# A change to a kernel

A Trainium2 kernel in raw Bass. Each change is traced through the code before it is run; then its result is given, and at the end why.

## The inputs

From the reference program:

~~~python
kernel_name = 'mk_lm_tower_d2_tok_ids1024_r4_63945b'
~~~

The reference program's inputs, by name, type and shape:

~~~text
x: int32 [16, 128]
L0_tok_domain_map: int32 [50257]
L0_tok_emb_table: float32 [50257, 256]
L0_tok_W_exp: float32 [8, 32, 256]
L0_tok_W_proj: float32 [8, 256, 32]
L0_attn_W_dq: float32 [128, 256]
L0_attn_W_uq: float32 [256, 128]
L0_attn_W_dkv: float32 [128, 256]
L0_attn_W_uk: float32 [256, 128]
L0_attn_W_uv: float32 [256, 128]
L0_attn_W_o: float32 [256, 256]
L0_ffn_gate_w: float32 [256, 8]
L0_ffn_gate_b: float32 [8]
L0_ffn_expert_w: float32 [8, 256, 256]
L0_ffn_expert_b: float32 [8, 256]
L1_attn_conv_w: float32 [256, 4]
L1_attn_in_w: float32 [64, 256]
L1_attn_in_b: float32 [64]
L1_attn_dt_w: float32 [16, 256]
L1_attn_dt_b: float32 [16]
L1_attn_tr_w: float32 [64, 16]
L1_attn_out_w: float32 [256, 64]
L1_attn_out_b: float32 [256]
L1_ffn_w_gate: float32 [704, 256]
L1_ffn_w_up: float32 [704, 256]
L1_ffn_w_down: float32 [256, 704]
~~~

## The kernel

This version passes the check below. Parts that the changes do not touch are left out, as marked.

~~~python
import concourse.bass as bass
from concourse import mybir
from contextlib import ExitStack
F32 = mybir.dt.float32
BF16 = mybir.dt.bfloat16
I32 = mybir.dt.int32
ALU = mybir.AluOpType
ACT = mybir.ActivationFunctionType
AX = mybir.AxisListType
SEQS = 16
T = 128
D = 256
KD = D // 128
DOMAINS = 8
EXPAND = 32
# ... lines 16 to 32 left out
PAIRS = SEQS // 2
EXPONENT_BITS = 0x7F800000
HALF_BIT = 0x00400000
MAGIC = float(2 ** 22)
# ... lines 37 to 45 left out
def tower(nc, ids, domain_map, emb_table, w_expand, w_project, w_dq, w_uqT, w_dq_rows, w_dkv,
          w_uq, w_uk, w_uv, w_oT, gate_w, gate_b, expert_w, expert_b, conv_w, in_wT, in_b, dt_wT,
          dt_b, tr_wT, out_wT, out_b, w_gate, w_up, w_down, out):
    ctx = ExitStack()
    with ctx:
        def sb(name, shape, dt=F32):
            return ctx.enter_context(nc.sbuf_tensor(name, shape, dt))
        def sem(name):
            return ctx.enter_context(nc.semaphore(name))
        def sems(name, count):
            return [sem(f"{name}{k}") for k in range(count)]
# ... lines 57 to 65 stand in the diff
        minus_half = sb("minus_half", [128, 1])
        ln_eps_col = sb("ln_eps_col", [128, 1])
        ones_row = sb("ones_row", [1, 128])
        wexp_sb = sb("wexp_sb", [128, KD, D])
        wproj_sb = sb("wproj_sb", [128, KD, D])
        wdq_sb = sb("wdq_sb", [128, KD, LATENT])
        wdkv_sb = sb("wdkv_sb", [128, KD, LATENT])
        keff_sb = sb("keff_sb", [LATENT, D])
        head_rows = sb("head_rows", [128, 8])
        of_parity = sb("of_parity", [128, 2])
# ... lines 76 to 90 left out
        wd_raw = w_raw[:, WEIGHT_PIECES - KD:, :]
        wgu_tmp = sb("wgu_tmp", [128, 2 * INNER // 128, D])
        w_tmp = wgu_tmp[:].rearrange("p k n -> p (k n)")[:, 0:INNER]
        w_mag = sb("w_mag", [128, INNER])[:]
        w_sc = sb("w_sc", [128, 3, INNER // BLOCK])
        wuqT_own = sb("wuqT_own", [128, D])
        wguT = sb("wguT", [128, KD, 2 * INNER])
        wdT = sb("wdT", [128, KI, D])
        early = wguT[:].rearrange("p k n -> p (k n)")
        wuq_sb, wuk_sb, wuv_sb = (early[:, c * D:(c + 1) * D].rearrange("p (k n) -> p k n", k=KD)
# ... lines 101 to 110 stand in the diff
        qT = sb("qT", [128, 2, KD, T])
        kT = sb("kT", [128, 2, 2, KD, T])
        v_aug = sb("v_aug", [T, 2, HEADS, GROUP])
        yT = sb("yT", [128, 2, HEADS * GROUP // 128, T])
        neg_max = sb("neg_max", [T, 2, HEADS])
        probs = sb("probs", [T, 2, HEADS, T])
        probsT = sb("probsT", [T, 2, HEADS, T])
        rsum = sb("rsum", [T, 2, HEADS])
        y_tok = sb("y_tok", [T, 2, D])
        n2_tok = sb("n2_tok", [T, 2, D])
# ... lines 121 to 135 left out
        proj_all = sb("proj_all", [STATE, T, SEQS])
        drive = sb("drive", [STATE, T, SEQS])
        gated_all = probs[0:STATE, 1].rearrange("p h q -> p (h q)").rearrange("p (t s) -> p t s", s=SEQS)
        u_now = sb("u_now", [STATE, SEQS])
# ... lines 140 to 151 left out
        psum = ctx.enter_context(nc.psum_tensor("psum", [128, 8, 512], F32))
        pq = psum[:, 0:4, :]
        pback = [psum[:, 4 + u, :] for u in (0, 1)]
        pfront = [psum[:, 6 + u, :] for u in (0, 1)]
        pgu = [psum[:, 3 * u:3 * u + 3, :].rearrange("p b n -> p (b n)") for u in (0, 1)]
        poutp, pxT = psum[:, 6, 0:D], psum[:, 6, D:2 * D]
        pdown = psum[:, 7, 0:D]
        ids_loaded = sem("ids_loaded")
        a_weights, a_rest = sem("a_weights"), sem("a_rest")
        b_weights = sem("b_weights")
        gathered = sems("gathered", 3)
        stored = sems("stored", 2)
# ... lines 164 to 170 stand in the diff
        wt_copied = sem("wt_copied")
# ... lines 172 to 178 stand in the diff
        xnT_done, nT_ready = sem("xnT_done"), sem("nT_ready")
        lat_done, lat_ready = sem("lat_done"), sem("lat_ready")
        q_done, q_ready = sem("q_done"), sem("q_ready")
        k_done, k_ready = sem("k_done"), sem("k_ready")
        v_done, v_ready = sem("v_done"), sem("v_ready")
        s_done, s_max, p_ready = sems("s_done", 4), sems("s_max", 4), sems("p_ready", 4)
        pt_done, pt_ready = sems("pt_done", 4), sems("pt_ready", 4)
        yT_ready, yT_back = sem("yT_ready"), sem("yT_back")
        y_done, y_rsum, y_scaled, h2_done = sem("y_done"), sem("y_rsum"), sem("y_scaled"), sem("h2_done")
        xn2T_done, n2T_ready = sem("xn2T_done"), sem("n2T_ready")
        gate_done, gate_max, gate_exp = sem("gate_done"), sem("gate_max"), sem("gate_exp")
        gate_step = sems("gate_step", 5)
        w_ready = sem("w_ready")
        wT_done, wT_ready, bias_done = sem("wT_done"), sem("wT_ready"), sem("bias_done")
        moe_done, moe_read = sems("moe_done", 4), sems("moe_read", 4)
        mix_step = sems("mix_step", 2)
        h3_done = sem("h3_done")
        xn3T_done, n3T_ready = sem("xn3T_done"), sem("n3T_ready")
        in_done, p_stored, dt_ready = sem("in_done"), sem("p_stored"), sem("dt_ready")
        delta_done, d_stored = sem("delta_done"), sem("d_stored")
        silu_done, u_ready = sem("silu_done"), sem("u_ready")
        w_step = sem("w_step")
        st_ready, outp_done, h4_done = sem("st_ready"), sem("outp_done"), sem("h4_done")
        qx = sems("qx", 9)
        xqT_done, xqT_ready = sem("xqT_done"), sem("xqT_ready")
        gu_done, sil_gate, hm_ready = sem("gu_done"), sem("sil_gate"), sem("hm_ready")
        qh = sems("qh", 9)
# ... lines 206 to 212 stand in the diff
            eng.wait_ge(s, value)
        def wait_apart(eng, s, value):
            if not isinstance(value, int):
                eng.wait_ge(s, 1)
            eng.wait_ge(s, value)
        def counts(eng, i):
            if isinstance(i, int):
                return 2 * i, [2 * i + 1, 2 * i + 2]
            return eng.snap(2 * i), [eng.snap(2 * i + 1), eng.snap(2 * i + 2)]
        def count(eng, i, u, ahead=0):
            return 2 * i + u + ahead + 1 if isinstance(i, int) else eng.snap(2 * i + (u + ahead + 1))
# ... lines 224 to 226 left out
        def later(eng, n, by):
            return n + by if isinstance(n, int) else eng.snap(n + by)
        def seq(tensor, i, u):
            if isinstance(i, int):
                return tensor[:, 2 * i + u, :]
            return tensor[:, bass.ds(2 * i + u, 1), :].rearrange("p s d -> p (s d)")
# ... lines 233 to 238 left out
        a_loads = [
            (wexp_sb[:], w_expand.rearrange("(k p) n -> p k n", p=128)),
            (wproj_sb[:], w_project.rearrange("(k p) n -> p k n", p=128)),
# ... lines 242 to 272 left out
        def _(sp):
# ... lines 274 to 280 left out
            sp.wait_ge(h3_done, SEQS)
            for j in range(TILES):
                sp.dma_start(by_time[:, j, :], hidden[STEPS * j:STEPS * (j + 1), :, :]).then_inc(turned[min(j, 2)], 16)
# ... lines 284 to 290 left out
        def _(pool):
            def gather(pair):
                for b in (2 * pair, 2 * pair + 1):
                    for dst, table in ((hidden[:, b, :], emb_table), (dom_i[:, b:b + 1], domain_map)):
                        pool.indirect_dma_start(
                            out=dst, out_offset=None, in_=table,
                            in_offset=bass.IndirectOffsetOnAxis(ap=ids_sb[:, b:b + 1], axis=0)
                        ).then_inc(gathered[min(pair, 2)], 16)
            pool.wait_ge(ids_loaded, 16)
            gather(0)
            pool.memset(ident[:], 1.0).then_inc(pool_set, 1)
            pool.memset(ident_bf[:], 1.0).then_inc(pool_set, 1)
# ... lines 303 to 310 stand in the diff
            pool.affine_select(out=ident_bf[:], in_=ident_bf[:], compare_op=ALU.is_equal, fill=0.0,
                               base=0, pattern=[[-1, 128]], channel_multiplier=1).then_inc(pool_set, 1)
            pool.affine_select(out=causal_bf[:], in_=causal_bf[:], compare_op=ALU.is_ge, fill=MASKED,
                               base=0, pattern=[[0, HPQ], [-1, 128]], channel_multiplier=1).then_inc(pool_set, 1)
            def rstd_of(k, u, n):
                pool.wait_ge(ln_aggr[k], n)
                pool.tensor_tensor(rstd[:, k, u, :], meanvar[:, k, u, 1:2], ln_eps_col[:],
                                   ALU.add).then_inc(ln_eps[k], 1)
# ... lines 319 to 324 stand in the diff
                first = isinstance(i, int) and i == 0
                if front:
                    if isinstance(i, int):
# ... lines 328 to 334 stand in the diff
                    gather(2)
                if front:
                    rstd_of(0, 0, fn[0])
                    rstd_of(0, 1, fn[1])
                if first:
                    gather(3)
                if back:
                    rstd_of(1, 0, n[0])
                if first:
                    gather(4)
# ... lines 345 to 352 left out
                if first:
                    gather(7)
                    pool.wait_ge(gathered[2], 64 * (PAIRS - 2))
# ... lines 356 to 361 left out
            def rescale(values, scales, dst, given, n):
                v3, d3 = (x.rearrange("p (b e) -> p b e", e=BLOCK) for x in (values, dst))
                pool.tensor_tensor(d3, v3, scales.unsqueeze(2).to_broadcast(list(v3.shape)),
                                   ALU.mult).then_inc(given, 1)
# ... lines 366 to 396 left out
        def _(pe):
            mm = nc.tensor.matmul
            pe.wait_ge(a_weights, 16 * ATTENTION_LOADS)
            for k in range(KD):
                last = mm(pfront[0][:, 0:LATENT], wuq_sb[:, k, :], wuk_sb[:, k, :],
                          start=(k == 0), stop=(k == KD - 1))
            last.then_inc(prep_pe, 1)
            for k in range(KD):
                last = mm(pback[0][:, 0:D], wuv_sb[:, k, :], woT_sb[:, k, :],
                          start=(k == 0), stop=(k == KD - 1))
            last.then_inc(prep_pe, 1)
            pe.wait_ge(prep_copied, 1)
            mm(pfront[1][:, 0:D], uk_prod[:], wdqr_sb[:], start=True, stop=True).then_inc(prep_pe, 1)
            pe.wait_ge(pool_set, CONSTANTS + 3)
            def transposes(bank, src, rows=T, chunks=KD):
                for k in range(chunks):
                    last = nc.tensor.transpose(bank[:, k * 128:k * 128 + rows], src[:, k * 128:(k + 1) * 128],
                                               ident[:])
                return last
# ... lines 416 to 421 stand in the diff
                            wait(pe, moe_read[g], before)
                        else:
                            pe.wait_ge(p_ready[g], n[0])
                    if 0 in quarters:
                        pe.wait_ge(q_ready, n[u])
                        pe.wait_ge(k_ready, n[u])
                    for j in range(HPQ):
                        for g in quarters:
                            mm(pq[:, g, j * T:(j + 1) * T], qT[g * GROUP:(g + 1) * GROUP, u, j // 2, :],
                               kT[g * GROUP:(g + 1) * GROUP, u, j % 2, j // 2, :], start=(j == 0),
                               stop=False, skip_group_check=True)
                    for g in quarters:
                        mm(pq[:, g, :], ident_bf[:], causal_bf[:].rearrange("p h q -> p (h q)"),
# ... lines 435 to 445 left out
                def attend(u, g):
# ... lines 447 to 450 left out
                    for j in range(HPQ):
                        last = mm(pback[u][j * GROUP:(j + 1) * GROUP, g * T:(g + 1) * T],
# ... lines 453 to 460 left out
                def gate_input(u):
                    if isinstance(i, int) and 2 * i + u == 0:
# ... lines 463 to 465 left out
                def gate(u):
                    pe.wait_ge(n2T_ready, n[u])
                    mm(pback[u][:, 0:EXPERTS], ones_row[:], gateb_sb[:], start=True, stop=False)
                    for k in range(KD):
                        last = mm(pback[u][:, 0:EXPERTS], n2T[:, u, k, :], gatew_sb[:, k, :],
                                  start=False, stop=(k == KD - 1))
                    last.then_inc(gate_done, 1)
                def experts(u, g):
# ... lines 474 to 479 left out
                    for k in range(KD):
                        last = mm(pq[:, g, :], n2T[:, u, k, :],
# ... lines 482 to 487 left out
                def expert_bias(u):
                    pe.wait_ge(wT_ready, n[u])
                    mm(pback[u][:, 0:D], wT[:, u, :], expb_sb[:], start=True, stop=True).then_inc(bias_done, 1)
# ... lines 491 to 493 left out
                def recurrence_inputs(u):
                    if isinstance(i, int) and 2 * i + u == 0:
# ... lines 496 to 499 left out
                    for x, (j, k) in enumerate(steps):
                        m = STATE + RANK if j == TAPS - 1 else STATE
                        last = mm(pback[u][0:m, 0:T], intap[:, j, k, 0:m], n3T[:, u, k, j:j + T],
                                  start=(x == 0), stop=(x == len(steps) - 1), skip_group_check=True)
                    last.then_inc(in_done, 1)
                def delta(u):
                    pe.wait_ge(dt_ready, n[u])
                    pe.wait_ge(p_stored, n[u])
                    mm(pback[u][0:STATE, 0:T], trw_sb[STATE:, :], dt_act[STATE:, u, :],
                       start=True, stop=True).then_inc(delta_done, 1)
                def heads(u, ready, w, x, done):
                    pe.wait_ge(ready, fn[u])
                    for c in range(KD):
                        last = mm(pfront[u][:, c * T:(c + 1) * T], w[:, c * 128:(c + 1) * 128], x,
                                  start=True, stop=True)
                    last.then_inc(done, 1)
                def values(u):
                    pe.wait_ge(k_ready, fn[u])
                    mm(pfront[u][:, 0:D], latT[:, u, 1, :], veff_sb[:], start=True, stop=True).then_inc(v_done, 1)
                def compress(u):
                    pe.wait_ge(nT_ready, fn[u])
                    for c, w in enumerate((wdq_sb, wdkv_sb)):
                        for k in range(KD):
# ... lines 523 to 548 stand in the diff
                    if job == 0:
                        pe.wait_ge(w_step, WEIGHT_STEPS * WEIGHT_PIECES)
                        pe.wait_ge(v_ready, SEQS)
                    if job > 1:
                        pe.wait_ge(wt_copied, job - 1)
                    bank = pfront[job % 2]
                    if job < GU_JOBS:
                        tiles = range(2 * job, min(2 * job + 2, GU_TILES))
                        for x, m in enumerate(tiles):
                            for k in range(KD):
                                at = (k * len(tiles) + x) * 128
                                last = nc.tensor.transpose(bank[:, at:at + 128],
                                                           wgu_raw[:, m, k * 128:(k + 1) * 128], ident[:])
                    else:
                        for x in (0, 1):
                            k = 2 * (job - GU_JOBS) + x
                            rows = min(128, INNER - 128 * k)
                            for m in range(KD):
                                at = x * D + m * 128
                                last = nc.tensor.transpose(bank[0:rows, at:at + 128],
                                                           wd_raw[:, m, k * 128:k * 128 + rows], ident[:])
                    last.then_inc(wt_pe, 1)
                if front:
                    expand(0)
                if not front:
                    weights_transposed(0)
                if back:
                    scores(1, (0, 1))
                if front:
                    expand(1)
                if not front:
                    weights_transposed(1)
                if back:
                    scores(1, (2, 3))
                    if not front:
                        weights_transposed(2)
# ... lines 585 to 608 stand in the diff
                    probs_transposed(1, 1)
                    probs_transposed(1, 2)
                    attended_transposed(0)
                    probs_transposed(1, 3)
                    attend(1, 0)
                    attend(1, 1)
                if not front:
                    weights_transposed(5)
                    weights_transposed(6)
                if front:
                    for u in (0, 1):
                        pe.wait_ge(ln_norm[0], fn[u])
                        transposes(pfront[u], n_tok[:, u, :]).then_inc(xnT_done, 1)
# ... lines 622 to 626 left out
                if not front:
                    weights_transposed(7)
                    weights_transposed(8)
# ... lines 630 to 673 left out
            pe.wait_ge(moe_read[3], SEQS)
            pe.wait_ge(d_stored, SEQS)
            pe.wait_ge(wt_copied, WEIGHT_JOBS)
            def outp(j):
# ... lines 678 to 680 left out
                mm(poutp, stT[:, j % 2, :], outw_sb[:], start=True, stop=True).then_inc(outp_done, 1)
# ... lines 682 to 685 left out
            def gate_up(j):
                u = j % 2
                pe.wait_ge(xqT_ready, j + 1)
                for c in range(3):
                    c0, c1 = c * 512, min((c + 1) * 512, 2 * INNER)
                    for k in range(KD):
                        last = mm(pgu[u][:, c0:c1], xqT[:, u, k, :], wguT[:, k, c0:c1],
# ... lines 693 to 704 left out
            def down(j):
                u = j % 2
                wait(pe, res_ready, j)
                for k in range(KI):
# ... lines 709 to 711 left out
                    last = mm(pdown, hqT[0:rows, u, k, :], wdT[0:rows, k, :],
# ... lines 713 to 731 left out
        def _(act):
            def copy(dst, src, s, **kw):
                nc.scalar.activation(dst, src, ACT.Copy, **kw).then_inc(s, 1)
            act.wait_ge(prep_pe, 1)
            copy(uk_prod[:], pfront[0][:, 0:LATENT], prep_copied)
            act.wait_ge(prep_pe, 2)
            copy(veff_sb[:], pback[0][:, 0:D], prep_copied)
            def by_chunk(dst, src):
                copy(dst.rearrange("l (c g x) -> l c g x", c=KD, x=GROUP),
# ... lines 741 to 743 left out
            by_chunk(keff_sb[:], pfront[1][:, 0:D])
            act.wait_ge(dve_set, 6)
            def body(i, front, back):
                before, n = counts(act, i) if back else (None, None)
                fbefore, fn = counts(act, i + 1) if front else (None, None)
# ... lines 749 to 757 left out
                def probs_out(u, g):
                    act.wait_ge(pt_done[g], n[u])
                    copy(probsT[:, u, HPQ * g:HPQ * (g + 1), :].rearrange("p h q -> p (h q)"),
                         pq[:, g, :], pt_ready[g])
                def gate_input(u):
                    act.wait_ge(xn2T_done, n[u])
                    copy(n2T[:, u].rearrange("p k t -> p (k t)"), pback[u][:, 0:D], n2T_ready)
# ... lines 765 to 768 left out
                def gate_transposed(u):
                    act.wait_ge(wT_done, n[u])
                    copy(wT[:, u, :], pback[u][0:EXPERTS, 0:T], wT_ready)
                def recurrence_transposed(u):
                    act.wait_ge(xn3T_done, n[u])
                    copy(n3T[:, u, :, TAPS - 1:], pback[u][:, 0:D].rearrange("p (k t) -> p k t", k=KD), n3T_ready)
# ... lines 775 to 778 left out
                def queries(u):
                    act.wait_ge(q_done, fn[u])
                    copy(qT[:, u].rearrange("p g t -> p (g t)"), pfront[u][:, 0:D], q_ready, scale=HS ** -0.5)
                def keys(u):
                    act.wait_ge(k_done, fn[u])
                    for r in (0, 1):
                        last = nc.scalar.activation(kT[:, u, r].rearrange("p g t -> p (g t)"), pfront[u][:, 0:D],
                                                    ACT.Identity, scale=of_parity[:, r:r + 1])
                    last.then_inc(k_ready, 1)
                def weights_transposed(job):
                    act.wait_ge(wt_pe, job + 1)
                    bank = pfront[job % 2]
                    if job < GU_JOBS:
                        a, b = 256 * job, min(256 * (job + 1), 2 * INNER)
                        copy(wguT[:, :, a:b], bank[:, 0:KD * (b - a)].rearrange("p (k n) -> p k n", k=KD), wt_copied)
                    else:
                        k = 2 * (job - GU_JOBS)
                        if job < WEIGHT_JOBS - 1:
                            copy(wdT[:, k:k + 2, :], bank[:, :].rearrange("p (k n) -> p k n", k=2), wt_copied)
                        else:
                            rows = INNER - 128 * (KI - 1)
                            nc.scalar.activation(wdT[:, k, :], bank[:, 0:D], ACT.Copy)
                            copy(wdT[0:rows, k + 1, :], bank[0:rows, D:2 * D], wt_copied)
# ... lines 802 to 808 stand in the diff
                    if not front:
                        weights_transposed(0)
                    exps(1, 0)
                    exps(1, 1)
                    if not front:
                        weights_transposed(1)
                    exps(1, 2)
                    exps(1, 3)
                    if not front:
                        weights_transposed(2)
                        weights_transposed(3)
                def attended(u):
                    act.wait_ge(y_done, n[u])
                    copy(yT[:, u].rearrange("p c t -> p (c t)"), pback[u][:, :], yT_ready)
# ... lines 823 to 838 stand in the diff
                        probs_out(1, g)
                    if not front:
                        weights_transposed(5)
                        weights_transposed(6)
                if front:
                    for u in (0, 1):
                        act.wait_ge(xnT_done, fn[u])
                        copy(nT[:, u].rearrange("p k t -> p (k t)"), pfront[u][:, 0:D], nT_ready)
                if back:
                    attended(1)
                    if not front:
                        weights_transposed(7)
                        weights_transposed(8)
# ... lines 852 to 876 left out
            def gated(t):
                if t == 0:
                    act.wait_ge(d_stored, SEQS)
                wait(act, u_ready, t)
                nc.scalar.activation(gated_all[:, t, :], u_now[:], ACT.Silu).then_inc(silu_done, 1)
            def x_transposed(j):
                act.wait_ge(xqT_done, j + 1)
                copy(xqT[:, j % 2].rearrange("p k t -> p (k t)"), pxT, xqT_ready)
# ... lines 885 to 896 left out
            def h_transposed(j):
                u = j % 2
                act.wait_ge(hqT_done[0], j + 1)
                copy(hqT[:, u, 0:4, :].rearrange("p k t -> p (k t)"), pgu[u][:, 0:512], hqT_ready[0])
# ... lines 901 to 903 left out
                copy(hqT[0:rows, u, KI - 1, :], pgu[u][0:rows, 640:768], hqT_ready[1])
# ... lines 905 to 938 left out
        def _(dve):
            V = nc.vector
            def fp4(k, src, tmp, size, sc, steps, n):
                s3, t3 = (x.rearrange("p (b e) -> p b e", e=BLOCK) for x in (src, tmp))
                def per_block(c):
                    return sc[:, c, :].unsqueeze(2).to_broadcast([s3.shape[0], s3.shape[1], BLOCK])
# ... lines 945 to 950 left out
                elif k == 1:
                    V.tensor_scalar(sc[:, 1, :], sc[:, 0, :], -1.0 / 6.0, -1e-12, ALU.mult,
                                    ALU.min).then_inc(steps[1], 1)
                elif k == 2:
                    V.tensor_scalar(sc[:, 0, :], sc[:, 1, :], -TIE_DOWN, None, ALU.mult).then_inc(steps[2], 1)
                elif k == 3:
                    V.reciprocal(sc[:, 2, :], sc[:, 0, :]).then_inc(steps[3], 1)
                elif k == 4:
                    V.tensor_tensor(t3, s3, per_block(2), ALU.mult).then_inc(steps[4], 1)
                elif k == 6:
                    V.scalar_tensor_tensor(out=tmp, in0=size, scalar=LEAST_SIZE, in1=tmp, op0=ALU.max,
                                           op1=ALU.add).then_inc(steps[6], 1)
# ... lines 963 to 968 stand in the diff
            V.memset(ones_row[:], 1.0).then_inc(dve_set, 1)
            dve.wait_ge(pool_set, CONSTANTS + 1)
            V.tensor_reduce(head_rows[:], ident[:].rearrange("p (h d) -> p h d", d=HS), AX.X,
                            ALU.add).then_inc(dve_set, 1)
            dve.wait_ge(dve_set, 5)
            V.tensor_reduce(of_parity[:], head_rows[:].rearrange("p (g r) -> p r g", r=2), AX.X,
                            ALU.add).then_inc(dve_set, 1)
            def taps():
                dve.wait_ge(a_rest, 16 * (len(a_loads) - ATTENTION_LOADS))
                for j in range(TAPS):
                    for k in range(KD):
                        if j == TAPS - 1:
                            last = V.scalar_tensor_tensor(out=intap[:, j, k, 0:STATE], in0=inw_sb[:, k, :],
                                                          scalar=convw_sb[:, k, j:j + 1], in1=inw_sb[:, k, :],
                                                          op0=ALU.mult, op1=ALU.add)
                        else:
# ... lines 985 to 1001 stand in the diff
            def ln_aggregate(k, u, n):
                wait_apart(dve, ln_stats[k], n)
                V.bn_aggr(meanvar[:, k, u, :], stats[:, k, u, :]).then_inc(ln_aggr[k], 1)
            def ln_stat(k, u, n, x, ready):
                ln_stats_of(k, u, n, x, ready)
                ln_aggregate(k, u, n)
            def ln_apply(k, u, n, x, dst):
                dve.wait_ge(ln_rstd[k], n)
                V.tensor_scalar(dst, x, meanvar[:, k, u, 0:1], rstd[:, k, u, :], ALU.subtract,
                                ALU.mult).then_inc(ln_norm[k], 1)
            def body(i, front, back):
                before, n = counts(dve, i) if back else (None, None)
                fbefore, fn = counts(dve, i + 1) if front else (None, None)
# ... lines 1015 to 1020 left out
                def probs_out(u, g):
                    dve.wait_ge(pt_done[g], n[u])
                    V.tensor_copy(probsT[:, u, HPQ * g:HPQ * (g + 1), :].rearrange("p h q -> p (h q)"),
                                  pq[:, g, :]).then_inc(pt_ready[g], 1)
                def attention_out(u):
# ... lines 1026 to 1029 left out
                    V.tensor_tensor(y_tok[:, u, :].rearrange("p (h d) -> p h d", h=HEADS), yv[:, :, 0:HS],
                                    rsum[:, u, :].unsqueeze(2).to_broadcast([T, HEADS, HS]),
                                    ALU.mult).then_inc(y_scaled, 1)
                    dve.wait_ge(y_scaled, n[u])
                    V.tensor_tensor(seq(hidden, i, u), seq(hidden, i, u), y_tok[:, u, :], ALU.add).then_inc(h2_done, 1)
                    ln_stat(1, u, n[u], seq(hidden, i, u), h2_done)
# ... lines 1036 to 1039 left out
                def gate_weights(u):
# ... lines 1041 to 1043 left out
                    V.tensor_scalar(g_prob[:, u, :], g_exp[:, u, :], g_small[:, u, 2:3], None,
                                    ALU.mult).then_inc(gate_step[1], 1)
                    dve.wait_ge(gate_step[1], n[u])
                    V.scalar_tensor_tensor(out=g_kept[:, u, :], in0=g_prob[:, u, :], scalar=THRESHOLD,
                                           in1=g_prob[:, u, :], op0=ALU.is_ge, op1=ALU.mult,
                                           accum_out=g_small[:, u, 3:4]).then_inc(gate_step[2], 1)
                    dve.wait_ge(gate_step[2], n[u])
                    V.scalar_tensor_tensor(out=g_small[:, u, 4:5], in0=g_small[:, u, 3:4], scalar=0.0,
                                           in1=g_small[:, u, 3:4], op0=ALU.is_equal,
# ... lines 1053 to 1056 left out
                    V.tensor_scalar(g_w[:, u, :], g_kept[:, u, :], g_small[:, u, 5:6], None,
                                    ALU.mult).then_inc(w_ready, 1)
                def mix(u):
                    chains = (acc, acc2)
                    dve.wait_ge(w_ready, n[u])
                    for g in range(QUARTERS):
# ... lines 1063 to 1065 left out
                        for x in range(EPQ):
                            a, e = chains[x], EPQ * g + x
                            p = pq[:, g, x * D:(x + 1) * D]
                            if g == 0:
                                last = V.tensor_scalar(a[:, u, :], p, g_w[:, u, e:e + 1], None, ALU.mult)
                            else:
                                last = V.scalar_tensor_tensor(out=a[:, u, :], in0=p, scalar=g_w[:, u, e:e + 1],
                                                              in1=a[:, u, :], op0=ALU.mult, op1=ALU.add)
# ... lines 1074 to 1080 left out
                    V.tensor_tensor(seq(hidden, i, u), seq(hidden, i, u), acc[:, u, :], ALU.add).then_inc(h3_done, 1)
                    ln_stat(2, u, n[u], seq(hidden, i, u), h3_done)
                def step_major(tensor, u, steps=T):
                    if isinstance(i, int):
                        return tensor[:, 0:steps, 2 * i + u]
                    return tensor[:, 0:steps, bass.ds(2 * i + u, 1)].rearrange("p t s -> p (t s)")
# ... lines 1087 to 1090 left out
                def deltas(u):
                    dve.wait_ge(delta_done, n[u])
                    dve.wait_ge(p_stored, n[u])
                    V.tensor_scalar(u_now[:, 2 * i + u:2 * i + u + 1] if isinstance(i, int) else u_now[:, bass.ds(2 * i + u, 1)],
                                    pback[u][0:STATE, 0:1], 1.0, None, ALU.mult)
                    V.tensor_tensor(step_major(drive, u, T - 1), pback[u][0:STATE, 1:T], step_major(proj_all, u, T - 1),
                                    ALU.add).then_inc(d_stored, 1)
                def values(u):
                    dve.wait_ge(v_done, fn[u])
                    V.tensor_copy(v_aug[:, u, :, 0:HS],
                                  pfront[u][:, 0:D].rearrange("p (h d) -> p h d", h=HEADS)).then_inc(v_ready, 1)
                def weights(k):
                    if isinstance(i, int):
                        return
                    raw = w_raw[:, bass.ds(i - 1, 1), :].rearrange("p c n -> p (c n)")
                    r3, t3 = (x.rearrange("p (b e) -> p b e", e=BLOCK) for x in (raw, w_tmp))
                    def per_block(c):
                        return w_sc[:, c, :].unsqueeze(2).to_broadcast([128, INNER // BLOCK, BLOCK])
                    if k == 0:
                        dve.wait_ge(b_weights, 16 * len(b_loads))
                    else:
                        dve.wait_ge(w_step, dve.snap(WEIGHT_STEPS * i + (k - WEIGHT_STEPS)))
# ... lines 1113 to 1115 left out
                    elif k == 1:
                        V.tensor_scalar(w_sc[:, 1, :], w_sc[:, 0, :], 1.0 / 6.0, 1e-12, ALU.mult,
                                        ALU.max).then_inc(w_step, 1)
                    elif k == 2:
                        V.tensor_scalar(w_sc[:, 0, :], w_sc[:, 1, :], TIE_DOWN, None, ALU.mult).then_inc(w_step, 1)
                    elif k == 3:
                        V.reciprocal(w_sc[:, 2, :], w_sc[:, 0, :]).then_inc(w_step, 1)
                    elif k == 4:
                        V.tensor_tensor(t3, r3, per_block(2), ALU.mult).then_inc(w_step, 1)
                    elif k == 5:
                        V.tensor_scalar(w_mag.bitcast(I32), w_tmp.bitcast(I32), EXPONENT_BITS, HALF_BIT,
                                        ALU.bitwise_and, ALU.bitwise_or).then_inc(w_step, 1)
                    elif k == 6:
                        V.tensor_scalar(w_mag, w_mag, 1.5, MAGIC, ALU.max, ALU.mult).then_inc(w_step, 1)
                    elif k == 7:
                        V.tensor_tensor(w_tmp, w_tmp, w_mag, ALU.add).then_inc(w_step, 1)
                    elif k == 8:
# ... lines 1133 to 1146 stand in the diff
                    expanded(0)
                if back:
                    weights(0)
                    maxima(1, (0, 1))
                if front:
                    expanded(1)
                if back:
                    maxima(1, (2, 3))
                    for g in range(3):
                        probs_out(0, g)
# ... lines 1157 to 1159 left out
                if front:
                    for u in (0, 1):
                        dve.wait_ge(proj_done, fn[u])
                        V.scalar_tensor_tensor(out=seq(hidden, i + 1, u), in0=pfront[u][:, 0:D], scalar=0.1,
                                               in1=seq(hidden, i + 1, u), op0=ALU.mult, op1=ALU.add).then_inc(h1_done, 1)
                        ln_stat(0, u, fn[u], seq(hidden, i + 1, u), h1_done)
                    for u in (0, 1):
                        ln_apply(0, u, fn[u], seq(hidden, i + 1, u), n_tok[:, u, :])
                if back:
                    attention_out(0)
                    ln_apply(1, 0, n[0], seq(hidden, i, 0), n2_tok[:, 0, :])
# ... lines 1171 to 1173 left out
                    ln_apply(1, 1, n[1], seq(hidden, i, 1), n2_tok[:, 1, :])
# ... lines 1175 to 1177 left out
                    ln_apply(2, 0, n[0], seq(hidden, i, 0), n3_tok[:, 0, :])
                    mix(1)
                    projected(0)
                    ln_apply(2, 1, n[1], seq(hidden, i, 1), n3_tok[:, 1, :])
                    for k in range(4, 9):
                        weights(k)
                    projected(1)
                if front:
                    values(0)
                if back:
                    deltas(0)
                if front:
                    values(1)
                if back:
                    deltas(1)
# ... lines 1193 to 1200 stand in the diff
                if t + 1 < T:
                    dve.wait_ge(silu_done, t + 1)
                    V.tensor_tensor(u_now[:], gated_all[:, t, :], drive[:, t, :], ALU.add).then_inc(u_ready, 1)
            def add_outp(j):
                dve.wait_ge(outp_done, j + 1)
                if j <= 2:
                    dve.wait_ge(turned[j], 16 * (TILES - 2) if j == 2 else 16)
                V.tensor_tensor(by_time[:, j, :], poutp, by_time[:, j, :], ALU.add).then_inc(h4_done, 1)
            def x_stats(j):
                ln_stats_of(3, j % 2, j + 1, by_time[:, j, :], h4_done)
# ... lines 1211 to 1220 left out
            def h_product(j):
# ... lines 1222 to 1224 left out
                V.tensor_tensor(hm[:, u, :], sil[:, u, :], pgu[u][:, INNER:2 * INNER],
                                ALU.mult).then_inc(hm_ready, 1)
# ... lines 1227 to 1332 left out
def kernel(**inputs):
# ... lines 1334 to 1338 left out
    laid = {
# ... lines 1340 to 1342 left out
        "w_expand": x["L0_tok_W_exp"].reshape(DOMAINS * EXPAND, D).T,
        "w_project": x["L0_tok_W_proj"].transpose(0, 2, 1).reshape(DOMAINS * EXPAND, D),
# ... lines 1345 to 1374 left out
    args.append(nc.dram_tensor("result", (SEQS, T, D), F32, kind="ExternalOutput").ap())
# ... lines 1376 to 1378 left out
~~~

## The check

Each version is built for the chip and then run in the instruction-level simulator with its race detector on. The run must end, and the outputs must be finite and agree with the reference within bounds. A version can fail by a data race, a semaphore race, a deadlock, NaN or inf, wrong values, a read of memory that it has not written, or a refusal by the build. The simulator fills memory that was never written with NaN and refuses most reads of bytes that still belong to an earlier tile.

## Change 1, to the kernel above

~~~diff
--- before.py
+++ after.py
@@ -57,9 +57,7 @@
         hidden = sb("hidden", [T, SEQS, D])
         ids_sb = sb("ids_sb", [T, SEQS], I32)
         dom_i = sb("dom_i", [T, SEQS], I32)
-        dom_f = sb("dom_f", [T, SEQS])
-        dom_no = sb("dom_no", [T, DOMAINS])
-        routed = sb("routed", [T, SEQS, DOMAINS])
+        dom_of = sb("dom_of", [128, KD])
         ident = sb("ident", [128, 128])
         ident_bf = sb("ident_bf", [128, 128], BF16)
         causal_bf = sb("causal_bf", [128, HPQ, 128], BF16)
@@ -101,10 +99,9 @@
                                   for c in range(3))
         wdqr_sb, wuqT_raw, wuqT_sb = early[:, 3 * D:4 * D], early[:, 4 * D:5 * D], wuqT_own[:]
         woT_sb = early[:, 5 * D:7 * D].rearrange("p (k n) -> p k n", k=KD)
-        x_tok = sb("x_tok", [T, 2, D])
-        xT = sb("xT", [128, 2, KD, T])
-        e_tok = sb("e_tok", [T, 2, D])
-        eT = sb("eT", [128, 2, KD, T])
+        x_tok = sb("x_tok", [T, 2, D + 128])
+        xT = sb("xT", [128, 2, KD + 1, T])
+        eT = sb("eT", [128, KD, 2, T])
         n_tok = sb("n_tok", [T, 2, D])
         nT = sb("nT", [128, 2, KD, T])
         latT = sb("latT", [LATENT, 2, 2, T])
@@ -164,7 +161,7 @@
         turned = sems("turned", 3)
         pool_set = sem("pool_set")
         dve_set = sem("dve_set")
-        route_step = sem("route_step")
+        domains_set = sem("domains_set")
         prep_pe = sem("prep_pe")
         prep_copied = sem("prep_copied")
         wt_pe = sem("wt_pe")
@@ -172,7 +169,6 @@
         base_copied = sem("base_copied")
         baseT_done, xT_ready = sem("baseT_done"), sem("xT_ready")
         expand_done, masked = sem("expand_done"), sem("masked")
-        maskT_done, eT_ready = sem("maskT_done"), sem("eT_ready")
         proj_done, h1_done = sem("proj_done"), sem("h1_done")
         ln_stats, ln_aggr = sems("ln_stats", 4), sems("ln_aggr", 4)
         ln_eps, ln_rstd, ln_norm = sems("ln_eps", 4), sems("ln_rstd", 4), sems("ln_norm", 4)
@@ -206,7 +202,7 @@
         hqT_done, hqT_ready = sems("hqT_done", 2), sems("hqT_ready", 2)
         down_done, res_ready = sem("down_done"), sem("res_ready")
         block = ctx.enter_context(nc.Block())
-        CONSTANTS = 5 + DOMAINS
+        CONSTANTS = 5
         def wait(eng, s, value):
             if isinstance(value, int) and value <= 0:
                 return
@@ -303,8 +299,6 @@
             pool.memset(causal_bf[:], 0.0).then_inc(pool_set, 1)
             pool.memset(minus_half[:], -0.5).then_inc(pool_set, 1)
             pool.memset(ln_eps_col[:], LN_EPS).then_inc(pool_set, 1)
-            for d in range(DOMAINS):
-                pool.memset(dom_no[:, d:d + 1], float(d)).then_inc(pool_set, 1)
             pool.wait_ge(pool_set, CONSTANTS)
             pool.affine_select(out=ident[:], in_=ident[:], compare_op=ALU.is_equal, fill=0.0, base=0,
                                pattern=[[-1, 128]], channel_multiplier=1).then_inc(pool_set, 1)
@@ -319,6 +313,8 @@
                 pool.wait_ge(ln_eps[k], n)
                 pool.tensor_tensor(rstd[:, k, u, :], rstd[:, k, u, :], minus_half[:],
                                    ALU.pow).then_inc(ln_rstd[k], 1)
+            def own_domain(i, u):
+                return dom_i[:, 2 * i + u:2 * i + u + 1] if isinstance(i, int) else dom_i[:, bass.ds(2 * i + u, 1)]
             def body(i, front, back):
                 before, n = counts(pool, i) if back else (None, None)
                 fbefore, fn = counts(pool, i + 1) if front else (None, None)
@@ -328,7 +324,8 @@
                         pool.wait_ge(gathered[i + 1], 64)
                     for u in (0, 1):
                         wait(pool, baseT_done, fbefore)
-                        pool.tensor_copy(x_tok[:, u, :], seq(hidden, i + 1, u)).then_inc(base_copied, 1)
+                        pool.tensor_copy(x_tok[:, u, D:], own_domain(i + 1, u).to_broadcast([T, 128])).then_inc(base_copied, 1)
+                        pool.tensor_copy(x_tok[:, u, 0:D], seq(hidden, i + 1, u)).then_inc(base_copied, 1)
                 if not back:
                     gather(1)
                 if first:
@@ -416,6 +413,7 @@
             def body(i, front, back):
                 before, n = counts(pe, i) if back else (None, None)
                 fbefore, fn = counts(pe, i + 1) if front else (None, None)
+                copied = [4 * (i + 1) + 2 * u + 2 if isinstance(i, int) else pe.snap(4 * i + (2 * u + 6)) for u in (0, 1)]
                 def scores(u, quarters):
                     for g in quarters:
                         if u == 0:
@@ -523,26 +521,23 @@
                             last = mm(pfront[u][:, c * T:(c + 1) * T], w[:, k, :], nT[:, u, k, :],
                                       start=(k == 0), stop=(k == KD - 1))
                     last.then_inc(lat_done, 1)
-                def expand(u):
-                    pe.wait_ge(xT_ready, fn[u])
+                def expand(c):
+                    pe.wait_ge(xT_ready, fn[1])
                     for k in range(KD):
-                        last = mm(pfront[u][:, 0:D], xT[:, u, k, :], wexp_sb[:, k, :],
+                        last = mm(pfront[c][:, 0:2 * T], wexp_sb[:, k, c * 128:(c + 1) * 128], xT[:, :, k, :],
                                   start=(k == 0), stop=(k == KD - 1))
                     last.then_inc(expand_done, 1)
-                def masked_transposed(u):
-                    pe.wait_ge(masked, fn[u])
-                    transposes(pfront[u], e_tok[:, u, :]).then_inc(maskT_done, 1)
                 def project(u):
-                    pe.wait_ge(eT_ready, fn[u])
-                    for k in range(KD):
-                        last = mm(pfront[u][:, 0:D], eT[:, u, k, :], wproj_sb[:, k, :],
-                                  start=(k == 0), stop=(k == KD - 1))
+                    pe.wait_ge(masked, fn[1])
+                    for c in range(KD):
+                        last = mm(pfront[u][:, 0:D], eT[:, c, u, :], wproj_sb[:, c, :],
+                                  start=(c == 0), stop=(c == KD - 1))
                     last.then_inc(proj_done, 1)
                 if front:
                     for u in (0, 1):
-                        pe.wait_ge(base_copied, fn[u])
+                        pe.wait_ge(base_copied, copied[u])
                         wait(pe, v_ready, later(pe, fbefore, u - 1))
-                        transposes(pfront[u], x_tok[:, u, :]).then_inc(baseT_done, 1)
+                        transposes(pfront[u], x_tok[:, u, :], chunks=KD + 1).then_inc(baseT_done, 1)
                 if back:
                     scores(0, range(QUARTERS))
                 def weights_transposed(job):
@@ -585,24 +580,18 @@
                         weights_transposed(3)
                     probs_transposed(0, 0)
                 if front:
-                    masked_transposed(0)
+                    project(0)
                 if back:
                     probs_transposed(0, 1)
                 if front:
-                    masked_transposed(1)
+                    project(1)
+                if not front:
+                    weights_transposed(4)
                 if back:
                     probs_transposed(0, 2)
                     probs_transposed(0, 3)
                     attend(0, 0)
-                if front:
-                    project(0)
-                if back:
                     attend(0, 1)
-                if front:
-                    project(1)
-                if not front:
-                    weights_transposed(4)
-                if back:
                     attend(0, 2)
                     probs_transposed(1, 0)
                     attend(0, 3)
@@ -802,7 +791,7 @@
                 if front:
                     for u in (0, 1):
                         act.wait_ge(baseT_done, fn[u])
-                        copy(xT[:, u].rearrange("p k t -> p (k t)"), pfront[u][:, 0:D], xT_ready)
+                        copy(xT[:, u].rearrange("p k t -> p (k t)"), pfront[u][:, 0:D + 128], xT_ready)
                 if back:
                     for g in range(QUARTERS):
                         exps(0, g)
@@ -823,16 +812,10 @@
                 def compressed(u):
                     act.wait_ge(lat_done, fn[u])
                     copy(latT[:, u].rearrange("p k t -> p (k t)"), pfront[u][:, 0:D], lat_ready)
-                def masked_transposed(u):
-                    act.wait_ge(maskT_done, fn[u])
-                    copy(eT[:, u].rearrange("p k t -> p (k t)"), pfront[u][:, 0:D], eT_ready)
-                if front:
-                    masked_transposed(0)
-                    masked_transposed(1)
-                if back:
-                    probs_out(0, 3)
+                if back:
                     if not front:
                         weights_transposed(4)
+                    probs_out(0, 3)
                     probs_out(1, 0)
                     attended(0)
                     for g in range(1, QUARTERS):
@@ -963,6 +946,9 @@
                 elif k == 7:
                     V.scalar_tensor_tensor(out=tmp, in0=size, scalar=LEAST_SIZE, in1=tmp, op0=ALU.max,
                                            op1=ALU.subtract).then_inc(steps[7], 1)
+            for d in range(DOMAINS):
+                k, p = divmod(d * EXPAND, 128)
+                V.memset(dom_of[p:p + EXPAND, k:k + 1], float(d)).then_inc(domains_set, 1)
             V.memset(v_aug[:], 1.0).then_inc(dve_set, 1)
             V.memset(n3T[:], 0.0).then_inc(dve_set, 1)
             V.memset(stT[:], 1.0).then_inc(dve_set, 1)
@@ -985,17 +971,6 @@
                             last = V.tensor_scalar(intap[:, j, k, 0:STATE], inw_sb[:, k, :],
                                                    convw_sb[:, k, j:j + 1], None, ALU.mult)
                 last.then_inc(dve_set, 1)
-            def route(part):
-                a, b = ((0, 2), (2, 4), (4, SEQS))[part]
-                dve.wait_ge(gathered[part], 32 * (b - a))
-                if part == 0:
-                    dve.wait_ge(pool_set, CONSTANTS)
-                V.tensor_copy(dom_f[:, a:b], dom_i[:, a:b]).then_inc(route_step, 1)
-                dve.wait_ge(route_step, 2 * part + 1)
-                V.tensor_tensor(routed[:, a:b, :], dom_f[:, a:b].unsqueeze(2).to_broadcast([T, b - a, DOMAINS]),
-                                dom_no[:].unsqueeze(1).to_broadcast([T, b - a, DOMAINS]),
-                                ALU.is_equal).then_inc(route_step, 1)
-                dve.wait_ge(route_step, 2 * part + 2)
             def ln_stats_of(k, u, n, x, ready):
                 wait_apart(dve, ready, n)
                 V.bn_stats(stats[:, k, u, :], x).then_inc(ln_stats[k], 1)
@@ -1133,14 +1108,13 @@
                         V.tensor_tensor(w_tmp, w_tmp, w_mag, ALU.subtract).then_inc(w_step, 1)
                     elif k == 9:
                         V.tensor_tensor(r3, t3, per_block(1), ALU.mult).then_inc(w_step, 1)
-                if front and isinstance(i, int) and i < 1:
-                    route(i + 1)
-                def expanded(u):
-                    dve.wait_ge(expand_done, fn[u])
-                    V.tensor_tensor(e_tok[:, u, :].rearrange("p (n e) -> p n e", n=DOMAINS),
-                                    pfront[u][:, 0:D].rearrange("p (n e) -> p n e", n=DOMAINS),
-                                    seq(routed, i + 1, u).unsqueeze(2).to_broadcast([T, DOMAINS, EXPAND]),
-                                    ALU.mult).then_inc(masked, 1)
+                def expanded(c):
+                    if isinstance(i, int):
+                        dve.wait_ge(domains_set, DOMAINS)
+                    dve.wait_ge(expand_done, fn[c])
+                    V.scalar_tensor_tensor(out=eT[:, c, :, :], in0=xT[:, :, KD, :], scalar=dom_of[:, c:c + 1],
+                                           in1=pfront[c][:, 0:2 * T].rearrange("p (u t) -> p u t", u=2),
+                                           op0=ALU.is_equal, op1=ALU.mult).then_inc(masked, 1)
                 if back:
                     maxima(0, range(QUARTERS))
                 if front:
@@ -1193,8 +1167,6 @@
                     weights(9)
                 if not back:
                     taps()
-                if isinstance(i, int) and i == 0:
-                    route(2)
             over_pairs(dve, body)
             dve.wait_ge(d_stored, SEQS)
             def advance(t):
~~~

### Trace

1. The hunks in order, effects only.
 - Buffers: `dom_f`, `dom_no`, `routed` and `e_tok` go. `dom_of [128,KD]` comes. `x_tok` becomes `[T,2,384]`, `xT` `[128,2,3,T]`, `eT` `[128,KD,2,T]`.
 - Semaphores: `route_step`, `maskT_done`, `eT_ready` go; `domains_set` comes. `CONSTANTS` goes from 13 to 5.
 - Pool: eight `dom_no` memsets go. `own_domain` comes. Two copies into `x_tok` per sequence now increment `base_copied`.
 - PE: `copied` thresholds, three-chunk transposes, `expand(c)` over both sequences, `project(u)` from `eT[:, c, u, :]`, no masked transpose, `project` and `weights_transposed(4)` moved earlier.
 - ACT: 384-column copy to `xT`, masked copies gone, `weights_transposed(4)` ahead of `probs_out(0,3)`.
 - DVE: eight `dom_of` memsets, `route` and its calls gone, `expanded(c)` as one `scalar_tensor_tensor`.

2. Space. Per partition the removals are 64+32+512+2048 = 2656 bytes. The additions are 1024 (`x_tok`) + 1024 (`xT`) + 8 = 2056 bytes. The total shrinks.

3. `pool_set`. The remaining memsets are `ident`, `ident_bf`, `causal_bf`, `minus_half`, `ln_eps_col`: 5. Three `affine_select`s bring 8. DVE waits `CONSTANTS + 1` = 6, when `ident` is selected; PE waits 8. All thresholds are reachable. `dve_set` is untouched, because the new memsets count on `domains_set`.

4. `dom_of`. `divmod(d*32,128)` gives (0,0),(0,32),(0,64),(0,96),(1,0)...(1,96). All 128 rows of both columns are written, at partition starts 0/32/64/96. Readers wait `domains_set` >= 8 when `i` is an int; the first body (i=-1) does so, and the loop bodies follow on the same queue. No read precedes the writes.

5. Does removing `route` lose the only wait on the gathers? DVE used to wait `gathered[part]`. Pool has `pool.wait_ge(gathered[i + 1], 64)` for i=-1 and 0, with 4 DMAs x 16 = 64, both `hidden` and `dom_i` included. In body 0 it has `pool.wait_ge(gathered[2], 64 * (PAIRS - 2))` = 384, six pairs x 64. So `dom_i` has landed before the Pool copy reads it. DVE first touches `hidden` of pair i+1 after `proj_done`, which follows `masked`, `expand_done`, `xT_ready`, `baseT_done`, `base_copied` and hence Pool's wait. The order survives by that chain.

6. Pool copies. `own_domain(i+1,u)` is `[T,1]` int32 broadcast to 128 fp32 columns; Pool works in SBUF only, so the operands are legal, and 0..7 is exact. The two copies write columns 256:384 and 0:256, disjoint. Each u gives +2: after pair 0 the counts are 2 and 4; pair 1 gives 6, 8. `copied` at i=-1 is 2, 4; at i=0 it is 6, 8; dynamic i=3: 4*3+6 = 18 and 20, against 4*4+2 = 18 and 20. They agree. Overwriting `x_tok` waits `baseT_done` >= 2(i+1), both transposes of the earlier pair.

7. Transposes. Chunks at columns 0, 128, 256 of bank 6+u, ending at 384 x 4 = 1536 bytes, inside 2 KiB. The third chunk has row t constant at domain(t), so its transpose has domain(t) in column t on every partition. ACT copies `pfront[u][:, 0:D + 128]`, 384 values, into `xT[:, u]`, also 3*128. Shapes match.

8. The write into bank 6 or 7 for the next pair waits `v_ready` >= fbefore-1 or fbefore. For i=0 these are 1 and 2: `values(0)` and `values(1)` of pair 0 have read their bank. For i=-1 both waits vanish. Then bank 7 was last used by the preparatory product that ACT copies to `keff_sb`, and no printed PE wait covers that read. That pair of accesses is the same before and after. Now PE needs `base_copied` >= 4 instead of 2, and a third transpose stands before it. Against that, eight tiny Pool memsets are gone; the gather of pair 0 was issued before them and its completion is still awaited. The change opens no new access here; a small doubt stays.

9. `expand(c)`. `wexp_sb[:, k, c*128:(c+1)*128]` is `[128,128]` stationary; `xT[:, :, k, :]` is `[128,2,128]` moving, 256 columns with a step of 384 between u. Output is 256 fp32 columns, one bank. Element counts agree, though the output is 2-D and the moving operand 3-D; the Trainium skill does not say whether a builder demands equal ranks. The instruction itself takes patterns of several dims. Result: partition p, column (u,t) = expansion column c*128+p. The wait `xT_ready >= fn[1]` means both banks were copied out, since ACT is strict FIFO and both increments are its own.

10. `expanded(c)`. in0 is SBUF `[128,2,128]`, in1 is PSUM rearranged to `[128,2,128]`, the scalar is fp32 `[128,1]`. Only one tensor comes from PSUM, as the Trainium skill's PSUM page requires, and only one tensor from SBUF, so no two-quadrant case. `(domain(t) == dom_of[p,c]) * value` keeps rows of the token's own domain: row c*128+p belongs to domain (c*128+p)/32. That is what the memsets hold.

11. `project(u)`. The wait `masked >= fn[1]` covers both chunks, needed since each chunk mixes both sequences, and it frees banks 6 and 7 from DVE reads. `eT[:, c, u, :]` is `[128,T]` and `wproj_sb[:, c, :]` holds rows c*128+p. The sum over c gives `[T,D]` for sequence u. Correct against `w_project` reshaped to `(DOMAINS*EXPAND, D)`.

12. Reuse of `xT` and `eT`. ACT rewrites `xT` after `baseT_done` of the next pair; PE by then has waited `masked >= fn[1]`, so DVE's read of the domain plane and PE's expands are over. DVE rewrites `eT` after having waited `proj_done` for both u. Neither overlaps.

13. Can the new PE order lock? PE: scores(0), expand(0), scores(1,01), expand(1), scores(1,23), probs_transposed(0,0), project(0), probs_transposed(0,1), project(1). DVE reaches `expanded(1)` after `maxima(1,(0,1))`, whose scores PE issued before. `maxima(1,(2,3))` and `probs_out(0,2)` come later on DVE and are not needed for `masked`. DVE waits `proj_done` after `probs_out(0,2)`, whose transpose comes after project(1) and waits for nothing from it. No cycle.

14. Last body, front False. PE issues wt(4) after probs_transposed(0,1), waiting `wt_copied` >= 3, which ACT gives in wt(2). ACT: wt(2), wt(3), wt(4), then probs_out(0,3). PE issues wt(4) before probs_transposed(0,3), in the same order as ACT. Under the old ACT order, probs_out(0,3) first would have been fine only with PE's old order; both moved together. wt(4) writes bank 6, wt(3) bank 7.

15. Body -1: transposes, expands, projects; DVE runs expanded(0), expanded(1), then the `proj_done` waits. Every count starts at 1 and 2. Lines 121 to 135 and others that might view the resized buffers are left out and are not judged.

16. Weighing. No certain fault was found. The riskiest new access is DVE's read of `xT[:, :, KD, :]` together with the shared `eT`; `pe.wait_ge(xT_ready, fn[1])` and `pe.wait_ge(masked, fn[1])` close it. Residual doubts are the 3-D moving operand and the start-up use of bank 7. The forecast is that the version passes.

Verdict before the run: it passes the check (chance of passing: 84 in 100).

### Result

The version passed the check. It also gave the right result on a Trainium2 chip.

## Why change 1 passed

A near version failed with a data race:

~~~text
RaceCondition: Serialization hazard (Pool instruction with Q7 core 2 writing SBUF partitions 32-47 then Pool instruction with Q7 core 0 writing SBUF partitions 32-47): the earlier instruction is Pool instruction #13 and engine Pool is only synchronized with Pool instructions through #4 when the current instruction issues; two Q7 cores both reading, or both writing, the same 16 SBUF partitions at the same time can corrupt data and hang the Pool engine (seen on trn2 hardware). Make the Pool engine wait for the earlier instruction's completion before it issues the current one.
Earlier instruction:
[cut]
~~~

From that version to this one:

~~~diff
--- before.py
+++ after.py
@@ -162,4 +162,5 @@
         pool_set = sem("pool_set")
         dve_set = sem("dve_set")
+        domains_set = sem("domains_set")
         prep_pe = sem("prep_pe")
         prep_copied = sem("prep_copied")
@@ -202,5 +203,5 @@
         down_done, res_ready = sem("down_done"), sem("res_ready")
         block = ctx.enter_context(nc.Block())
-        CONSTANTS = 5 + DOMAINS
+        CONSTANTS = 5
         def wait(eng, s, value):
             if isinstance(value, int) and value <= 0:
@@ -299,7 +300,4 @@
             pool.memset(minus_half[:], -0.5).then_inc(pool_set, 1)
             pool.memset(ln_eps_col[:], LN_EPS).then_inc(pool_set, 1)
-            for d in range(DOMAINS):
-                k, p = divmod(d * EXPAND, 128)
-                pool.memset(dom_of[p:p + EXPAND, k:k + 1], float(d)).then_inc(pool_set, 1)
             pool.wait_ge(pool_set, CONSTANTS)
             pool.affine_select(out=ident[:], in_=ident[:], compare_op=ALU.is_equal, fill=0.0, base=0,
@@ -949,4 +947,7 @@
                     V.scalar_tensor_tensor(out=tmp, in0=size, scalar=LEAST_SIZE, in1=tmp, op0=ALU.max,
                                            op1=ALU.subtract).then_inc(steps[7], 1)
+            for d in range(DOMAINS):
+                k, p = divmod(d * EXPAND, 128)
+                V.memset(dom_of[p:p + EXPAND, k:k + 1], float(d)).then_inc(domains_set, 1)
             V.memset(v_aug[:], 1.0).then_inc(dve_set, 1)
             V.memset(n3T[:], 0.0).then_inc(dve_set, 1)
@@ -1109,4 +1110,6 @@
                         V.tensor_tensor(r3, t3, per_block(1), ALU.mult).then_inc(w_step, 1)
                 def expanded(c):
+                    if isinstance(i, int):
+                        dve.wait_ge(domains_set, DOMAINS)
                     dve.wait_ge(expand_done, fn[c])
                     V.scalar_tensor_tensor(out=eT[:, c, :, :], in0=xT[:, :, KD, :], scalar=dom_of[:, c:c + 1],
~~~

The riskiest spot is filling `dom_of` in 32-row pieces. `V.memset(dom_of[p:p + EXPAND, k:k + 1], float(d))` keeps that work on DVE. The near version issued it as `pool.memset(...)` between full-width Pool memsets and `pool.wait_ge(pool_set, CONSTANTS)`.

In a Pool compute instruction the Q7 cores are counted from the operand's start partition. A start-0, full-width write gives partitions 32-47 to core 2, while the piece with p=32 gives them to core 0. The message reports exactly this pair of cores, with Pool synchronized only through #4 when the later one issues. The earlier one, #13, is likely the full-width `ln_eps_col` memset and the later one likely the first p=32 piece; the printed part names neither. The rule, from the message, is that Pool must wait for the earlier instruction first.

The old `dom_no[:, d:d + 1]` memsets all started at partition 0, so each core kept its rows. The new `x_tok` copies on Pool also start at 0.

The move has its own ordering. The Trainium skill's Vector engine page says program order does not make a per-partition scalar written by the same engine safe to read. `dve.wait_ge(domains_set, DOMAINS)` waits for all 8 increments before `scalar=dom_of[:, c:c + 1]` is read. `CONSTANTS = 5` matches the Pool memsets left.

The trace in hindsight. The forecast was right. Step 4 decided the risky write: all 128 rows of both columns are filled and `domains_set` >= 8 precedes the read. It did not ask why DVE rather than Pool, so the start-partition hazard was never weighed.

Step 8: "opens no new access here" is false; the transposes into bank 7 now cover 384 columns, not 256, though in the same bank.

Step 14: "fine only with PE's old order" is false; `wt(4)` waits for `wt_copied` >= 3, given by `wt(2)`, so the old ACT order shows no cycle with the new PE order.

Step 15: "Every count starts at 1 and 2" is false; `base_copied` is awaited at 2 and 4.

The build accepted step 9's moving operand. Step 8's start-up doubt raised no report, but no printed wait explains it. Step 13 used an order partly left out.

To carry over. When small fills at partition starts other than 0 are added to a Pool queue, check whether a different Q7 core wrote the same 16 partitions in an instruction not yet waited for. When they move to DVE, check for a semaphore wait before their values serve as a per-partition scalar.
